# A change to a kernel

A Trainium2 kernel in raw Bass. Each change is traced through the code before it is run; then its result is given, and at the end why.

## The inputs

The reference program's inputs, by name, type and shape:

~~~text
L0_attn_x: float32 [16, 256, 128]
L0_attn_A_log: float32 [128, 16]
L0_attn_D_param: float32 [128]
L0_attn_W_bc: float32 [128, 32]
L0_attn_W_dt: float32 [128, 64]
L0_attn_W_dtproj: float32 [64, 128]
L0_attn_b_dtproj: float32 [128]
L0_ffn_gate_w: float32 [8, 128]
L0_ffn_w1: float32 [8, 128, 512]
L0_ffn_b1: float32 [8, 512]
L0_ffn_w2: float32 [8, 512, 128]
L0_ffn_b2: float32 [8, 128]
L1_attn_W_Q: float32 [128, 128]
L1_attn_W_K: float32 [128, 128]
L1_attn_W_V: float32 [128, 128]
L1_ffn_gamma: float32 [128]
L1_ffn_beta: float32 [128]
L1_ffn_Wg: float32 [8, 128]
L1_ffn_bg: float32 [8]
L1_ffn_W1: float32 [8, 512, 128]
L1_ffn_b1: float32 [8, 512]
L1_ffn_W2: float32 [8, 128, 512]
L1_ffn_b2: float32 [8, 128]
~~~

## The kernel

This version passes the check below. Parts that the changes do not touch are left out, as marked.

~~~python
from contextlib import ExitStack
import concourse.bass as bass
from concourse import mybir
ALU = mybir.AluOpType
ACT = mybir.ActivationFunctionType
AX_X = mybir.AxisListType.X
F32, F16, BF16 = mybir.dt.float32, mybir.dt.float16, mybir.dt.bfloat16
I32, U32 = mybir.dt.int32, mybir.dt.uint32
P = 128
SEQ, SLEN, D = 16, 256, 128
NTOK = SEQ * SLEN
TILES = NTOK // P
GROUPS = 8
TG = TILES // GROUPS
GC = TG * P
NS = 16
RANK = 64
NE = 8
HID = 512
HC = HID // P
HEADS, HD = 16, 8
LN_EPS = 1e-5
TOP_EPS = (1e-9, 1e-8)
BLOCKS = 72
TICKS = ((0, 7, 10, 11, 11, 11, 11, 11), (9,) * GROUPS)
LATE = 6
# ... lines 27 to 39 left out
XIN = 4
XR = 8
RR = 4
AHEAD = 4
PAIRS = 2 * TILES
# ... lines 45 to 47 left out
assert BLOCKS >= 2 * TILES + NE - 1 and all(sum(t) == BLOCKS for t in TICKS) and BLOCKS % XR == 0 and XR % 2 == 0 and BLOCKS % RR == 0
CLOSE = sum(TICKS[0][:-1]) + NS
class Steps:
    def __init__(self, eng, sem):
        self.eng, self.sem, self.n = eng, sem, 0
# ... lines 53 to 55 left out
    def wait(self):
        self.eng.wait_ge(self.sem, self.n)
    def seq(self, ins):
        self.done(ins)
        self.wait()
def build(nc, a, out):
    ctx = ExitStack()
    with ctx:
        def sb(name, shape, dt=F32):
            return ctx.enter_context(nc.sbuf_tensor(name, shape, dt))
        def ps(name, shape, dt=F32):
            return ctx.enter_context(nc.psum_tensor(name, shape, dt))
        def sem(name):
            return ctx.enter_context(nc.semaphore(name))
# ... lines 70 to 75 left out
        x = sb("x", [P, TILES, D])
        xT = sb("xT", [P, NTOK])
        big = sb("big", [P, NTOK])
        parts = sb("parts", [P, NTOK], BF16)
        decay = sb("decay", [P, NS, GC])
        c_ring = sb("c_ring", [P, 2, GC])
        work = sb("work", [P, 8, GC])
# ... lines 83 to 87 left out
        b1_parts = sb("b1_parts", [P, P], F16)
# ... lines 89 to 92 left out
        arena = sb("arena", [P, 9 * HID // 2])
        res = sb("res", [P, RR, D])
        b1 = sb("b1", [P, 2 * 2 * NE * HC])
        idf = sb("idf", [P, P])
        idh = sb("idh", [P, P], F16)
# ... lines 98 to 107 stand in the diff
        wqkv = sb("wqkv", [P, 3 * D])
        gb = sb("gb", [P, 2, D])
        cols = sb("cols", [P, 2 + NS])
        avec = sb("avec", [P, NS])
        bgate = sb("bgate", [P, NE])
        stats = sb("stats", [P, TILES, 6])
        mean = sb("mean", [P, TILES])
        vare = sb("vare", [P, TILES])
        rstd = sb("rstd", [P, TILES])
        ntmp = sb("ntmp", [P, TILES])
        more = sb("more", [P, TILES])
        logits = sb("logits", [P, TILES, NE])
        mask = sb("mask", [P, TILES * NE], BF16)
        count = sb("count", [P, P])
        count_h = sb("count_h", [P, P], BF16)
        row_f = sb("row_f", [P, 1])
        topw = sb("topw", [P, 2, TILES])
        pair_of = sb("pair_of", [P, BLOCKS], I32)
        row_of = sb("row_of", [P, BLOCKS], I32)
        eid = sb("eid", [1, BLOCKS], I32)
        pb = ps("pb", [P, 4, GC])
        ph = ps("ph", [P, 2, HID])
# ... lines 130 to 136 stand in the diff
        s_stage = [sem(f"s_stage{i}") for i in range(8)]
        s_rout = [sem(f"s_rout{i}") for i in range(2)]
        s_rhi, s_rlo = sem("s_rhi"), sem("s_rlo")
        s_zero = sem("s_zero")
        s_low1, s_high1, s_inv, s_idx = sem("s_low1"), sem("s_high1"), sem("s_inv"), sem("s_idx")
# ... lines 142 to 147 left out
        s_dve = sem("s_dve")
        s_const = sem("s_const")
        s_aexp = sem("s_aexp")
        s_avec = sem("s_avec")
        s_whi, s_wlo = sem("s_whi"), sem("s_wlo")
        s_var, s_rstd = sem("s_var"), sem("s_rstd")
        s_xn = sem("s_xn")
        s_xnT = sem("s_xnT")
# ... lines 156 to 162 stand in the diff
        s_delta = sem("s_delta")
        s_mask, s_rank = sem("s_mask"), sem("s_rank")
        s_expin, s_expout = sem("s_expin"), sem("s_expout")
        s_topw = sem("s_topw")
        s_slot = sem("s_slot")
        s_lows = sem("s_lows")
        s_bb = sem("s_bb")
        s_cT = sem("s_cT")
# ... lines 171 to 195 left out
        count_i, row_i = arena[:, 0:P].bitcast(I32), arena[:, P:P + 1].bitcast(I32)
        at_f = mask[:, :].bitcast(F32).rearrange("p (k q) -> p k q", k=2)
        var2, rstd2, tmp2 = (stats[:, :, :].rearrange("p t c -> p (t c)")[:, i * TILES:(i + 1) * TILES] for i in range(3))
        empty = stats[:, :, :].rearrange("p t c -> p (t c)")[:, 0:BLOCKS]
        hid_f = arena[:, 0:FR * HID].rearrange("p (r c) -> p r c", r=FR)
        hid = arena[:, 0:2 * HID].rearrange("p (r c) -> p r c", r=2)
# ... lines 202 to 204 left out
        tmp_a, tmp_b = (arena[:, 2 * HID + k * GC:2 * HID + (k + 1) * GC] for k in range(2))
        yT = work[:, 7, :]
        q_of, v_of = (work[:, 0, :], work[:, 7, :]), (work[:, 2, :], work[:, 6, :])
        work_all = work[:, :, :].rearrange("p a c -> p (a c)")
        xn = work_all.rearrange("p (t c) -> p t c", c=D)
# ... lines 210 to 220 stand in the diff
            return bass.ds(g * GC + t * P, P)
        def col(i):
            return bass.ds(i, 1)
        def ticks_of(l, g):
            return range(sum(TICKS[l][:g]), sum(TICKS[l][:g + 1]))
        def inverted_at(c):
            return 3 + 2 * c
        def po_of(l, b):
            return pb[:, 3, 0:D] if l == 1 and b % 2 else po[:, 0:D]
        def turned(par):
            return ph[:, 0, :] if par else py
        def logs(g):
            return tmp_b if g % 2 else tmp_a
        def results(l, i):
            return big[:, i * GC:(i + 1) * GC] if l else decay[:, i, :]
        def highs(e, c):
            for i in range(CHUNK):
                q = c * CHUNK + i
                ins = e.tensor_scalar(high_one[:, c % 2, i, :], count_h[:, 0:BLOCKS], at_f[:, 1, q:q + 1],
# ... lines 240 to 254 left out
        def tick_at(g, n):
            if g == GROUPS - 1:
                return CLOSE - NS + n
            first = LATE if g == 1 else 0
            here = ticks_of(0, g)
            for i, tick in enumerate(here):
                if n == first + (2 * i + 1) * (NS - first) // (2 * len(here)):
# ... lines 262 to 269 left out
            return of
        @block.sync
        def _(e):
            part = TILES // XIN
            for i in range(XIN):
# ... lines 275 to 285 stand in the diff
                      for k in range(2) for l in range(2)]
            small += [(gbc[:, 0:1], a["gamma"].rearrange("o d -> d o")), (gbc[:, 1:2], a["beta"].rearrange("o d -> d o"))]
            assert len(small) == SMALL
            for dst, src in small:
                e.dma_start(dst, src).then_inc(s_small, 16)
# ... lines 291 to 303 left out
            for dst, src in ((wqkv[:, :], a["wqkv"]), (gb[:, 0, :], a["gamma"].to_broadcast([P, D])),
                             (gb[:, 1, :], a["beta"].to_broadcast([P, D]))):
                e.dma_start(dst, src).then_inc(s_late, 16)
            for l in range(2):
                for g in range(GROUPS):
                    e.wait_ge(s_rlo, l * GROUPS + g + 1)
                    e.dma_start(rows_dram[l][g * GC:(g + 1) * GC, :].rearrange("(t p) c -> p t c", p=P),
                                rows[:, g % 2, :, :]).then_inc(s_rout[g % 2], 16)
                    if l == 0:
                        e.wait_ge(s_cT, g + 1)
                        e.dma_start(c_dram[:, group(g)], c_stage[112:128, g % 2, :]).then_inc(s_cst[g % 2], 16)
# ... lines 315 to 317 left out
                if l == 0:
# ... lines 319 to 322 left out
                    for g in range(GROUPS):
                        for n in range(NS):
# ... lines 325 to 329 left out
                            e.dma_start(c_row(at), c_dram[n:n + 1, group(g)].to_broadcast([P, GC]))\
# ... lines 331 to 335 left out
                for turn_ in range(0, GROUPS // BACK):
                    for q in range(BACK):
                        g = turn_ * BACK + q
                        e.wait_ge(s_x1, g + (1 + l * GROUPS))
                        for k in range(2):
                            e.dma_start(results(l, 2 * q + k).rearrange("p (t c) -> p t c", t=TG),
                                        res_dram[l][bass.ds(g * GC + k * NTOK, GC), :].rearrange(
                                            "(t p) c -> p t c", p=P)).then_inc(s_back[q], 16)
        @block.gpsimd
        def _(e):
            st = Steps(e, s_pool)
            e.memset(ones[:, :], 1.0)
            e.memset(idf[:, :], 0.0)
            e.memset(idh[:, :], 0.0)
            e.memset(upper[:, :], 1.0)
            e.memset(pick[:, :], 0.0)
            e.memset(chosen[:, :], 0.0)
            e.memset(b2_parts[:, :], 0.0)
            e.iota(count_i, pattern=[[1, P]], base=0, channel_multiplier=0)
            st.seq(e.iota(row_i, pattern=[[0, 1]], base=0, channel_multiplier=1))
            e.affine_select(out=idf[:, :], in_=idf[:, :], compare_op=ALU.not_equal, fill=1.0, base=0,
                            pattern=[[-1, P]], channel_multiplier=1)
            e.affine_select(out=idh[:, :], in_=idh[:, :], compare_op=ALU.not_equal, fill=1.0, base=0,
# ... lines 359 to 367 stand in the diff
            e.memset(eid[:, :], 0).then_inc(s_const, 1)
            e.wait_ge(s_small, 16 * SMALL)
            e.tensor_copy(b2_parts[0:2 * NE, :], b2_raw[0:2 * NE, :])
            st.seq(e.tensor_copy(b2_parts[64:64 + 2 * NE, :], b2_raw[64:64 + 2 * NE, :]))
            e.tensor_tensor(b2_parts[64:64 + 2 * NE, :], b2_raw[64:64 + 2 * NE, :], b2_parts[64:64 + 2 * NE, :],
                            ALU.subtract).then_inc(s_b2p, 1)
            e.wait_ge(s_b2p, 1)
            def rows_low(l, g):
                e.wait_ge(s_rhi, l * GROUPS + g + 1)
                hi, lo = (rows[:, g % 2, :, k * D:(k + 1) * D] for k in range(2))
                e.tensor_tensor(lo, (xf if l else xn)[:, g * TG:(g + 1) * TG, :], hi, ALU.subtract).then_inc(s_rlo, 1)
            for i in range(2 * NE):
# ... lines 380 to 382 left out
                sl = slice(i * HID, (i + 1) * HID)
                e.tensor_tensor(w1l[:, sl], stage[:, i % 8, 0:HID], w1h[:, sl], ALU.subtract).then_inc(s_wlo, 1)
            e.wait_ge(s_wlo, 2 * NE)
            e.memset(starts, 0.0).then_inc(s_zero, 1)
            for l in range(2):
# ... lines 388 to 405 left out
                def send(b):
                    e.wait_ge(s_res, l * BLOCKS + b + 1)
                    e.indirect_dma_start(res_dram[l], bass.IndirectOffsetOnAxis(pair_of[:, b:b + 1], 0),
                                         res[:, b % RR, :], None, bounds_check=NRES - 1,
# ... lines 410 to 430 left out
                    for b in range(AHEAD):
                        fetch(b)
                for tick in range(BLOCKS + DRAIN) if l else range(CLOSE, BLOCKS + DRAIN):
                    blocks_tick(tick)
        @block.scalar
# ... lines 436 to 446 stand in the diff
                e.wait_ge(s_back[q], g // BACK * 32 + (32 + l * (32 * GROUPS // BACK)))
                for t in range(TG):
                    at = results(l, 2 * q + 1)[:, t * D:(t + 1) * D]
                    ins = e.activation(at, at, ACT.Identity, scale=topw[:, 1, col(g * TG + t)])
                ins.then_inc(s_scl, 1)
# ... lines 452 to 476 stand in the diff
                        st.done(e.activation(logs(k), logs(k), ACT.Exp, scale=-1.0))
                    st.wait()
                    for k in (g - 1, g):
                        e.activation(logs(k), logs(k), ACT.Ln, bias=1.0).then_inc(s_soft, 1)
            def weights_high(i):
                e.wait_ge(s_stage[i % 8], 32 if i >= NE else 16)
                sl = slice(i * HID, (i + 1) * HID)
                e.copy(w1h[:, sl], stage[:, i % 8, 0:HID]).then_inc(s_whi, 1)
            def rows_high(l, g):
                if l == 0:
                    e.wait_ge(s_xn, g + 1)
                else:
                    e.wait_ge(s_gb, g + 1)
# ... lines 490 to 507 stand in the diff
            def decay_of(g, n):
                e.wait_ge(s_scan, g * NS + (n + 1))
                inner = [v.rearrange("p (s t) -> p s t", t=SLEN)[:, :, 1:SLEN] for v in (decay[:, n, :], big[:, group(g)])]
                e.activation(inner[0], inner[1], ACT.Exp, scale=avec[:, n:n + 1]).then_inc(s_a, 1)
            def block_in(l, b):
                pair = (l * BLOCKS + b) // 2
                e.wait_ge(s_xr, pair + 1)
                if pair >= 2:
                    e.wait_ge(s_l1, 2 * pair - 2)
                e.copy(xrT[:, pair % 2, :], px[:, 0:4 * D]).then_inc(s_xrout, 1)
            def block_gelu(l, b):
# ... lines 519 to 522 left out
                e.activation(hid_f[:, b % FR, :], ph[:, b % 2, :], ACT.Gelu).then_inc(s_gelu, 1)
            def block_out(l, b):
# ... lines 525 to 527 left out
                e.copy(res[:, b % RR, :], po_of(l, b)).then_inc(s_res, 1)
# ... lines 529 to 535 left out
            def lows(c):
# ... lines 537 to 539 left out
                for i in range(CHUNK):
                    q = c * CHUNK + i
                    ins = e.activation(low_one[:, c % 2, i, :], count_h[:, :], ACT.Abs, scale=-1.0,
                                       bias=at_f[:, 0, q:q + 1])
                st.seq(ins)
                one = low_one[:, c % 2, :, :].rearrange("p i c -> p (i c)")
                e.activation(one, one, ACT.Relu, scale=-1.0, bias=1.0).then_inc(s_lows, 1)
# ... lines 547 to 565 left out
            e.wait_ge(s_avec, 1)
            lows(0)
            for n in range(NS):
                decay_of(0, n)
            due = []
            for g in range(GROUPS):
                scan_group(g, due)
            e.wait_ge(s_const, 1)
# ... lines 574 to 580 stand in the diff
                                       bias=ntmp[:, col(g * TG + t)], scale=rstd[:, col(g * TG + t)])
                ins.then_inc(s_xn, 1)
# ... lines 583 to 589 stand in the diff
                    g = pair * 2 + par
                    e.wait_ge(s_xnT, g + (GROUPS + 1))
                    e.copy(xT[:, group(g)], turned(par)).then_inc(s_xT, 1)
                    normalise(g + 2)
            for g in range(GROUPS - 2, GROUPS):
                e.wait_ge(s_xnT, g + (GROUPS + 1))
                e.copy(xT[:, group(g)], turned(g % 2)).then_inc(s_xT, 1)
            def add_normalised(g):
                for t in range(TG):
                    ins = e.activation(x_all[:, tile(g, t)], x_all[:, tile(g, t)], ACT.Identity,
                                       bias=ntmp[:, col(g * TG + t)], scale=more[:, col(g * TG + t)])
# ... lines 601 to 605 left out
            def v_out(g):
# ... lines 607 to 609 left out
                e.copy(v_of[g % 2].rearrange("p (t c h) -> p t c h", t=TG, c=HD),
                       pb[:, 2, :].rearrange("p (t h c) -> p t c h", t=TG, c=HD)).then_inc(s_v, 1)
            def head_exps(g):
                for k, at in enumerate((q_of[g % 2], work[:, 1, :])):
                    e.wait_ge(s_qks, g * 2 + (k + 2))
                    e.activation(at, at, ACT.Exp).then_inc(s_qke, 1)
# ... lines 616 to 630 left out
            for g in range(GROUPS + 2):
                if g < GROUPS:
                    weight(1, g)
                if g >= 2:
                    e.wait_ge(s_x1, g - 2 + (GROUPS + BACK + 1))
                    e.dma_start(out[bass.ds((g - 2) * GC, GC), :].rearrange("(t p) d -> p t d", p=P),
                                x[:, bass.ds((g - 2) * TG, TG), :]).then_inc(s_out, 16)
            e.wait_ge(s_out, 16 * GROUPS)
        @block.tensor
# ... lines 640 to 646 stand in the diff
                ins.then_inc(s_xnT, 1)
            def gate_logits(l, g, src):
                for t in range(TG):
                    at = (g * TG + t) * NE
                    ins = e.matmul(po[:, at:at + NE], src[:, tile(g, t)], gate1[:, :] if l else gate[:, 0, :],
                                   start=True, stop=True)
                ins.then_inc(s_lg, 1)
            def ranks(l):
                e.wait_ge(s_mask, l + 1)
# ... lines 656 to 687 stand in the diff
                if at >= 3:
                    e.wait_ge(s_scan, NS + at - 2)
                spread(g, n, at % 3, s_bb, 0)
            def y_sum(g, n):
                at = g * NS + n
# ... lines 693 to 699 left out
                e.matmul(py, idf[:, :], product_row(g * NS + n), start=(n == 0), stop=(n == NS - 1))\
# ... lines 701 to 711 left out
            def block_up(l, b, expert):
# ... lines 713 to 718 left out
                e.matmul(ph[:, b % 2, :].rearrange("p (c t) -> p c t", c=HC), b1_parts[:, :],
                         chosen[:, bass.ds(en * HC + l * NE * HC, HC)].unsqueeze(2).to_broadcast([P, HC, P]),
                         start=True, stop=False)
                for c in range(HC):
                    w = bass.ds(en * HID + (l * NE * HID + c * P), P)
                    o = ph[:, b % 2, c * P:(c + 1) * P]
# ... lines 725 to 728 left out
            def block_down(l, b, expert):
# ... lines 730 to 735 left out
                e.matmul(o, chosen[:, bass.ds(en + l * NE, 1)].to_broadcast([P, P]), b2_parts[:, :],
# ... lines 737 to 756 left out
            def to_tokens(g):
                e.wait_ge(s_yT, g + 1)
                for t in range(TG):
                    ins = e.transpose(py[:, t * P:(t + 1) * P], yT[:, t * P:(t + 1) * P], idf[:, :])
                ins.then_inc(s_yTT, 1)
            def scan_group(g, expert):
                for n in range(NS):
# ... lines 764 to 770 left out
                    if n == LATE and g == 1:
                        e.wait_ge(s_b1p, 1)
# ... lines 773 to 795 left out
            for g in range(GROUPS):
# ... lines 797 to 800 left out
                if g > 0:
                    e.wait_ge(s_xT, g + GROUPS)
                    gate_logits(1, g - 1, xT)
            e.wait_ge(s_xT, 2 * GROUPS)
            gate_logits(1, GROUPS - 1, xT)
            e.wait_ge(s_late, 48)
            def head_products(g):
# ... lines 808 to 810 left out
                for t in range(TG):
                    for k in range(3):
                        ins = e.matmul(pb[:, k, t * D:(t + 1) * D], xT[:, tile(g, t)], wqkv[:, k * D:(k + 1) * D],
# ... lines 814 to 831 left out
        def _(e):
            st = Steps(e, s_dve)
            e.sem_inc(s_scan, NS)
            e.sem_inc(s_x1, BACK)
            for free in (s_delta, s_att, s_qks, s_tran):
                e.sem_inc(free, 1)
            def stats_of(src, g):
                for t in range(TG):
# ... lines 840 to 861 stand in the diff
                                          mean[:, col(g * TG + t)],
                                          rstd[:, col(g * TG + t)], ALU.subtract, ALU.mult)
                return ins
            def lows(l, c):
                if c >= 2:
# ... lines 867 to 869 left out
                for i in range(CHUNK if l else 0):
                    q = c * CHUNK + i
                    e.tensor_scalar(low_one[:, c % 2, i, :], count_h[:, :], at_f[:, 0, q:q + 1], None,
# ... lines 873 to 877 left out
                e.tensor_scalar(high_row[:, c % 2, :, :].rearrange("p i c -> p (i c)"),
                                high_one[:, c % 2, :, :].rearrange("p i c -> p (i c)"), 0.0, row_f[:, 0:1],
                                ALU.is_gt, ALU.mult).then_inc(s_low1, 1)
            def rows_at(l):
# ... lines 882 to 884 left out
                st.seq(e.scalar_tensor_tensor(out=pair_of[:, :], in0=v, scalar=float(-P), in1=empty,
                                              op0=ALU.add, op1=ALU.add))
                e.tensor_scalar(row_of[:, :], pair_of[:, :], NTOK - 1, None, ALU.bitwise_and).then_inc(s_idx, 1)
            def route(l):
                full, scratch = [P, TILES, NE], [0]
# ... lines 890 to 892 left out
                def tk(v):
                    return v.rearrange("p (t k) -> p t k", t=TILES)
                top, topi = tk(place(256)), tk(place(256).bitcast(U32))
                two, first, second, spare = tk(place(64)), tk(place(256)), tk(place(256)), tk(place(256))
                totals, upto, dest = tk(place(256)), tk(place(256)), tk(place(256))
                over, per, ends, base = (place(n) for n in (NE * TILES, NE, NE, NE))
# ... lines 899 to 902 left out
                sums, second_e = place(TILES), place(TILES)
                for t in range(TILES):
                    ins = e.max(top[:, t, :], logits[:, t, :])
                st.seq(ins)
                for t in range(TILES):
# ... lines 908 to 910 left out
                number = count[:, 0:NE].unsqueeze(1).to_broadcast(full)
                e.tensor_tensor(first, number, two[:, :, 0:1].to_broadcast(full), ALU.is_equal)
                st.seq(e.tensor_tensor(second, number, two[:, :, 1:2].to_broadcast(full), ALU.is_equal))
                e.tensor_tensor(tk(mask[:, :]), first, second, ALU.add).then_inc(s_mask, 1)
                e.tensor_tensor(logits[:, :, :], logits[:, :, :], top[:, :, 0:1].to_broadcast(full),
                                ALU.subtract).then_inc(s_expin, 1)
                e.wait_ge(s_rank, l + 1)
                rank, tot = tk(py[:, 0:TILES * NE]), tk(py[:, TILES * NE:2 * TILES * NE])
                st.seq(e.tensor_copy(totals, tot))
                for n in range(NE):
                    ins = e.tensor_tensor_scan(upto[:, :, n], ones[:, 0:TILES], totals[:, :, n], 0.0, ALU.mult, ALU.add)
                st.seq(ins)
                st.seq(e.tensor_scalar(base, upto[:, TILES - 1, :], 1.0 / P, None, ALU.mult))
                over3 = over.rearrange("p (k j) -> p k j", k=NE)
                st.seq(e.tensor_tensor(over3, base.unsqueeze(2).to_broadcast([P, NE, TILES]),
                                       count[:, 0:TILES].unsqueeze(1).to_broadcast([P, NE, TILES]), ALU.is_gt))
                st.seq(e.tensor_reduce(per, over3, AX_X, ALU.add))
                st.seq(e.tensor_tensor_scan(ends, ones[:, 0:NE], per, 0.0, ALU.mult, ALU.add))
                st.seq(e.tensor_tensor(base, ends, per, ALU.subtract))
                st.seq(e.tensor_scalar(base, base, float(P), None, ALU.mult))
                st.seq(e.tensor_tensor(dest, rank, upto, ALU.add))
                st.seq(e.tensor_tensor(dest, dest, totals, ALU.subtract))
                st.seq(e.tensor_tensor(dest, dest, base.unsqueeze(1).to_broadcast(full), ALU.add))
                for k, chosen in enumerate((first, second)):
                    st.seq(e.tensor_tensor(spare, chosen, dest, ALU.mult))
                    st.seq(e.tensor_reduce(slotf[:, k, :], spare, AX_X, ALU.add))
# ... lines 937 to 941 left out
                st.seq(e.tensor_tensor(hits3, count[0:1, 0:BLOCKS].unsqueeze(2).to_broadcast([1, BLOCKS, NE]),
                                       ends[0:1, :].unsqueeze(1).to_broadcast([1, BLOCKS, NE]), ALU.is_ge))
                st.seq(e.tensor_reduce(hit[0:1, :], hits3, AX_X, ALU.add))
# ... lines 945 to 948 left out
                e.tensor_reduce(sums, logits[:, :, :], AX_X, ALU.add)
                st.seq(e.tensor_tensor(spare, second, logits[:, :, :], ALU.mult))
                st.seq(e.tensor_reduce(second_e, spare, AX_X, ALU.add))
                st.seq(e.scalar_tensor_tensor(out=sums, in0=sums, scalar=TOP_EPS[l], in1=second_e,
                                              op0=ALU.mult, op1=ALU.add))
                st.seq(e.tensor_scalar(sums, sums, 1.0, None, ALU.add))
                st.seq(e.reciprocal(topw[:, 0, :], sums))
                e.tensor_tensor(topw[:, 1, :], topw[:, 0, :], second_e, ALU.mult).then_inc(s_topw, 1)
                e.wait_ge(s_topw, l + 1)
            def combine(l, turn_, q):
                g = turn_ * BACK + q
                e.wait_ge(s_back[q], turn_ * 32 + (32 + l * (32 * GROUPS // BACK)))
                for t in range(TG):
                    at = x_all[:, tile(g, t)]
                    ins = e.scalar_tensor_tensor(out=at, in0=results(l, 2 * q)[:, t * D:(t + 1) * D],
                                                 scalar=topw[:, 0, col(g * TG + t)], in1=at,
                                                 op0=ALU.mult, op1=ALU.add)
                st.seq(ins)
                e.wait_ge(s_scl, l * GROUPS + g + 1)
# ... lines 968 to 998 stand in the diff
                e.tensor_tensor(big[:, group(g)], big[:, group(g)], log, ALU.add).then_inc(s_delta, 1)
                st.seq(e.engine_nop())
# ... lines 1001 to 1010 stand in the diff
                g = pair * 2
                normalise(work_all, x_all, g + 2).then_inc(s_xn, 1)
                scan_input(g + 1)
                above_zero(g + 1)
                normalise(work_all, x_all, g + 3).then_inc(s_xn, 1)
                scan_input(g + 2)
# ... lines 1017 to 1026 stand in the diff
            route(0)
            def block_out(l, b):
                at = l * BLOCKS + b
                e.wait_ge(s_l2, at + 1)
                if at >= RR:
                    e.wait_ge(s_sent[b % RR], 16 * (at // RR))
                e.tensor_copy(res[:, b % RR, :], po[:, 0:D]).then_inc(s_res, 1)
# ... lines 1034 to 1037 left out
            def drive(g, n):
                at = g * NS + n
                e.wait_ge(s_bb, at + 1)
                e.tensor_tensor(pb[:, at % 3, :], dx, pb[:, at % 3, :], ALU.mult).then_inc(s_bx, 1)
            def scan(g, n):
# ... lines 1043 to 1049 left out
                e.tensor_tensor_scan(product_row(at), decay[:, n, :], pb[:, at % 3, :],
                                     0.0, ALU.mult, ALU.add).then_inc(s_scan, 1)
# ... lines 1052 to 1057 left out
            def join(at):
                e.wait_ge(s_prod, single(at - 1))
                e.wait_ge(s_second, pairs(at))
                e.tensor_tensor(product_row(at - 1), product_row(at - 1), product_row(at), ALU.add).then_inc(s_pair, 1)
            def begin_scan(g):
                st.seq(e.tensor_tensor(dx, big[:, group(g)], xT[:, group(g)], ALU.mult))
                drive(g, 0)
            def skip_in(g):
                e.wait_ge(s_ysum, single(g * NS + NS - 1))
                e.scalar_tensor_tensor(out=yT, in0=xT[:, group(g)], scalar=cols[:, 1:2], in1=py,
                                       op0=ALU.mult, op1=ALU.add).then_inc(s_yT, 1)
            def end_scan(g):
                e.wait_ge(s_yTT, g + 1)
                e.tensor_tensor(x_all[:, group(g)], x_all[:, group(g)], py, ALU.add).then_inc(s_att, 1)
# ... lines 1072 to 1103 left out
            begin_scan(0)
            for g in range(GROUPS):
                scan_group(g)
            for turn_ in range(0, GROUPS // BACK):
                for q in range(BACK):
# ... lines 1109 to 1115 stand in the diff
            st.seq(e.tensor_tensor(tmp2, rstd[:, :], rstd[:, :], ALU.mult))
# ... lines 1117 to 1123 stand in the diff
            st.seq(e.tensor_scalar(tmp2, tmp2, -0.5, 1.5, ALU.mult, ALU.add))
            st.seq(e.tensor_tensor(rstd2, rstd2, tmp2, ALU.mult))
            e.wait_ge(s_late, 48)
            def scaled(g):
                e.wait_ge(s_xn, g + (GROUPS + 1))
                for t in range(TG):
                    at, i = tile(g, t), g * TG + t
                    ins = e.scalar_tensor_tensor(out=big[:, at], in0=work_all[:, at], scalar=rstd2[:, i:i + 1],
                                                 in1=gb[:, 0, :], op0=ALU.mult, op1=ALU.mult)
                ins.then_inc(s_xf, 1)
            def shifted(g):
                e.wait_ge(s_xf, g + 1)
                v = big[:, group(g)].rearrange("p (t c) -> p t c", t=TG)
                e.tensor_tensor(v, v, gb[:, 1, :].unsqueeze(1).to_broadcast([P, TG, D]), ALU.add).then_inc(s_gb, 1)
# ... lines 1138 to 1143 left out
            st.seq(e.tensor_tensor(logits[:, :, :], po[:, 0:TILES * NE].rearrange("p (t k) -> p t k", t=TILES),
                                   rstd2.unsqueeze(2).to_broadcast([P, TILES, NE]), ALU.mult))
            st.seq(e.tensor_tensor(logits[:, :, :], logits[:, :, :],
                                   bgate[:, :].unsqueeze(1).to_broadcast([P, TILES, NE]), ALU.add))
# ... lines 1148 to 1154 left out
            def head_shift(g):
                psq = pb[:, 0, :].rearrange("p (c d) -> p c d", d=HD)
                psk = pb[:, 1, :].rearrange("p (t h d) -> p t d h", t=TG, d=HD)
# ... lines 1158 to 1160 left out
                e.tensor_tensor(q_of[g % 2].rearrange("p (c d) -> p c d", d=HD), psq,
                                qmax.unsqueeze(2).to_broadcast([P, TG * HEADS, HD]), ALU.subtract).then_inc(s_qks, 1)
                e.tensor_tensor(k_.rearrange("p (t d h) -> p t d h", t=TG, d=HD), psk,
                                kmax.rearrange("p (t d) -> p t d", t=TG).unsqueeze(3).to_broadcast(
                                    [P, TG, HD, HEADS]), ALU.subtract).then_inc(s_qks, 1)
            def head_state(g):
                e.wait_ge(s_qke, g * 2 + 2)
                e.wait_ge(s_v, g + 2)
                e.tensor_reduce(qsum, q_of[g % 2].rearrange("p (c d) -> p c d", d=HD), AX_X, ALU.add)
                st.seq(e.tensor_reduce(ksum, k_.rearrange("p (c h) -> p c h", h=HEADS), AX_X, ALU.add))
                e.reciprocal(qsum, qsum)
                st.seq(e.reciprocal(ksum, ksum))
                for t in range(TG):
                    heads_last = product[:, 0, t, :].rearrange("p (d c h) -> p d c h", d=HD, c=HD)
                    kt = k_[:, t * D:(t + 1) * D].rearrange("p (d h) -> p d h", d=HD).unsqueeze(2).to_broadcast(last)
                    vt = v_of[g % 2][:, t * D:(t + 1) * D].rearrange("p (c h) -> p c h", c=HD).unsqueeze(1)\
                        .to_broadcast(last)
                    st.seq(e.tensor_tensor(heads_last, kt, vt, ALU.mult))
                    st.done(e.tensor_reduce(raw[:, t * HD * HD:(t + 1) * HD * HD].rearrange("p (d c) -> p d c", c=HD),
                                            heads_last, AX_X, ALU.add))
                st.wait()
                e.tensor_tensor(t_[:, 0:TG * HD * HD].rearrange("p (t c d) -> p t d c", t=TG, d=HD),
                                raw.rearrange("p (t d c) -> p t d c", t=TG, d=HD),
                                ksum.rearrange("p (t d) -> p t d", t=TG).unsqueeze(3).to_broadcast(
                                    [P, TG, HD, HD]), ALU.mult).then_inc(s_tran, 1)
                e.wait_ge(s_tran, g + 2)
            def head_out(g):
                for t in range(TG):
                    qt = q_of[g % 2][:, t * D:(t + 1) * D].rearrange("p (h d) -> p h d", d=HD).unsqueeze(2)\
                        .to_broadcast(full)
                    tt = t_[:, t * HD * HD:(t + 1) * HD * HD].rearrange("p (c d) -> p c d", d=HD)\
                        .unsqueeze(1).to_broadcast(full)
                    st.seq(e.tensor_tensor(product[:, 1, t, :].rearrange("p (h c d) -> p h c d", d=HD, c=HD),
                                           qt, tt, ALU.mult))
                    st.done(e.tensor_reduce(o_[:, t * D:(t + 1) * D],
                                            product[:, 1, t, :].rearrange("p (c d) -> p c d", d=HD), AX_X, ALU.add))
                st.wait()
                o3 = o_.rearrange("p (c d) -> p c d", d=HD)
                st.seq(e.tensor_tensor(o3, o3, qsum.unsqueeze(2).to_broadcast([P, TG * HEADS, HD]), ALU.mult))
                e.tensor_tensor(x_all[:, group(g)], x_all[:, group(g)], o_, ALU.add).then_inc(s_att, 1)
# ... lines 1201 to 1210 left out
def kernel(**inputs):
# ... lines 1212 to 1218 left out
    arrays = {
        "x": v[L0 + "x"].reshape(NTOK, D), "A_log": v[L0 + "A_log"], "D_param": v[L0 + "D_param"].reshape(D, 1),
        "W_bc": v[L0 + "W_bc"], "W_dt": v[L0 + "W_dt"], "W_dtproj": v[L0 + "W_dtproj"],
        "b_dt": v[L0 + "b_dtproj"].reshape(D, 1), "gate_0": v["L0_ffn_gate_w"].T, "gate_1": v["L1_ffn_Wg"].T,
# ... lines 1223 to 1227 left out
        "bg": v["L1_ffn_bg"].reshape(1, NE), "w1_1": v["L1_ffn_W1"].transpose(0, 2, 1),
# ... lines 1229 to 1239 left out
~~~

## The check

Each version is built for the chip and then run in the instruction-level simulator with its race detector on. The run must end, and the outputs must be finite and agree with the reference within bounds. A version can fail by a data race, a semaphore race, a deadlock, NaN or inf, wrong values, a read of memory that it has not written, or a refusal by the build. The simulator fills memory that was never written with NaN and refuses most reads of bytes that still belong to an earlier tile.

## Change 1, to the kernel above

~~~diff
--- before.py
+++ after.py
@@ -98,10 +98,12 @@
         table = sb("table", [1, 1])
         upper = sb("upper", [P, P], BF16)
         ones = sb("ones", [P, P], BF16)
-        pick = sb("pick", [96, 2 * NS], BF16)
+        pick = sb("pick", [P, 2 * NS], BF16)
         wbc = sb("wbc", [P, P])
         wdt = sb("wdt", [P, RANK])
         wdp = sb("wdp", [RANK, D])
+        wdtT = sb("wdtT", [RANK, D])
+        wdelta = sb("wdelta", [P, D])
         gate = sb("gate", [P, 2, NE])
         gate1 = sb("gate1", [P, NE])
         gbc = sb("gbc", [P, 2])
@@ -130,7 +132,8 @@
         px = ps("px", [P, 2 * GC], F16)
         po = ps("po", [P, GC])
         s_x = [sem(f"s_xin{i}") for i in range(XIN)]
-        s_small = sem("s_small")
+        s_small, s_first = sem("s_small"), sem("s_first")
+        s_wt, s_wtc, s_wc, s_wcc = sem("s_wt"), sem("s_wtc"), sem("s_wc"), sem("s_wcc")
         s_late = sem("s_late")
         s_b1T, s_b1h, s_b1p, s_b2p = sem("s_b1T"), sem("s_b1h"), sem("s_b1p"), sem("s_b2p")
         s_w2 = sem("s_w2")
@@ -156,7 +159,6 @@
         s_xT = sem("s_xT")
         s_lg = sem("s_lg")
         s_bc, s_parts = sem("s_bc"), sem("s_parts")
-        s_low, s_lowout = sem("s_low"), sem("s_lowout")
         s_pre = sem("s_pre")
         s_abs, s_relu = sem("s_abs"), sem("s_relu")
         s_soft = sem("s_soft")
@@ -210,11 +212,12 @@
         x_all = x[:, :, :].rearrange("p t c -> p (t c)")
         xf = big[:, :].rearrange("p (t c) -> p t c", t=TILES)
         logits_all = logits[:, :, :].rearrange("p t k -> p (t k)")
-        low = res[:, :, :].rearrange("p r c -> p (r c)")[0:RANK, 0:GC]
         product = decay_all.rearrange("p (k t c) -> p k t c", k=2, t=TG)
         py = pb[:, 3, :]
         c_stage = xrow[:, :, :].rearrange("p r c -> p (r c)").bitcast(F32).rearrange("p (k c) -> p k c", k=2)
-        SMALL = 22
+        SMALL = 12
+        FIRST = 10
+        PART = TILES // XIN
         def group(g):
             return bass.ds(g * GC, GC)
         def tile(g, t):
@@ -275,11 +278,7 @@
                 e.dma_start(x[:, i * part:(i + 1) * part, :],
                             a["x"][i * part * P:(i + 1) * part * P, :].rearrange("(t p) d -> p t d", p=P))\
                     .then_inc(s_x[i], 16)
-            small = [(wbc[:, 32 * q:32 * q + 32], a["W_bc"]) for q in range(4)]
-            small += [(wdt[:, :], a["W_dt"]), (wdp[:, :], a["W_dtproj"]), (gate[:, 0, :], a["gate_0"]),
-                      (gate[:, 1, :], a["gate_1"]), (cols[:, 0:1], a["b_dt"]),
-                      (cols[:, 1:2], a["D_param"]), (cols[:, 2:2 + NS], a["A_log"]),
-                                            (bgate[:, :], a["bg"].to_broadcast([P, NE]))]
+            small = [(gate[:, 1, :], a["gate_1"]), (bgate[:, :], a["bg"].to_broadcast([P, NE]))]
             small += [(b1[:, (2 * k + l) * NE * HC:(2 * k + l + 1) * NE * HC], a[f"b1_{l}"])
                       for k in range(2) for l in range(2)]
             small += [(b2_raw[64 * k + l * NE:64 * k + (l + 1) * NE, :], a[f"b2_{l}"].rearrange("o (n d) -> (o n) d", n=NE))
@@ -359,9 +358,9 @@
                             pattern=[[-1, P]], channel_multiplier=1)
             e.affine_select(out=upper[:, :], in_=upper[:, :], compare_op=ALU.is_gt, fill=0.0, base=0,
                             pattern=[[1, P]], channel_multiplier=-1)
-            for q in range(3):
+            for first in (0, 64, 96):
                 st.seq(e.affine_select(out=pick[:, :], in_=pick[:, :], compare_op=ALU.not_equal, fill=1.0,
-                                       base=-32 * q, pattern=[[-1, 2 * NS]], channel_multiplier=1))
+                                       base=-first, pattern=[[-1, 2 * NS]], channel_multiplier=1))
             for k in range(2):
                 st.seq(e.affine_select(out=chosen[:, :], in_=chosen[:, :], compare_op=ALU.not_equal, fill=1.0,
                                        base=-64 * k, pattern=[[-1, 2 * NE * HC]], channel_multiplier=1))
@@ -436,11 +435,16 @@
         def _(e):
             st = Steps(e, s_act)
             e.sem_inc(s_v, 1)
-            e.wait_ge(s_small, 16 * SMALL)
-            e.activation(avec[:, :], cols[:, 2:2 + NS], ACT.Exp).then_inc(s_aexp, 1)
-            def rstd_of(n):
+            first = [(wdt[:, :], a["W_dt"]), (wdp[:, :], a["W_dtproj"])]
+            first += [(wbc[:, 32 * q:32 * q + 32], a["W_bc"]) for q in range(4)]
+            first += [(gate[:, 0, :], a["gate_0"]), (cols[:, 0:1], a["b_dt"]), (cols[:, 1:2], a["D_param"]),
+                      (cols[:, 2:2 + NS], a["A_log"])]
+            assert len(first) == FIRST
+            for dst, src in first:
+                e.dma_start(dst, src).then_inc(s_first, 16)
+            def rstd_of(n, tiles):
                 e.wait_ge(s_var, n)
-                e.activation(rstd[:, :], vare[:, :], ACT.Sqrt).then_inc(s_rstd, 1)
+                e.activation(rstd[:, tiles], vare[:, tiles], ACT.Sqrt).then_inc(s_rstd, 1)
             def weight(l, g):
                 q = g % BACK
                 e.wait_ge(s_topw, l + 1)
@@ -452,25 +456,25 @@
             def gate_exp(n):
                 e.wait_ge(s_expin, n)
                 e.activation(logits_all, logits_all, ACT.Exp).then_inc(s_expout, 1)
-            rstd_of(1)
+            rstd_of(1, slice(0, PART))
+            e.wait_ge(s_wt, 1)
+            e.copy(wdtT[:, :], pb[0:RANK, 2, 0:P]).then_inc(s_wtc, 1)
+            e.wait_ge(s_wc, 1)
+            e.copy(wdelta[:, :], pb[:, 2, 2 * P:3 * P]).then_inc(s_wcc, 1)
             def channels_out(g):
                 e.wait_ge(s_xnT, g + 1)
                 e.copy(xT[:, group(g)], py).then_inc(s_xT, 1)
-            def low_out(g):
-                e.wait_ge(s_low, g + 1)
-                if g > 0:
-                    e.wait_ge(s_pre, g)
-                e.copy(low, pb[0:RANK, 2, :]).then_inc(s_lowout, 1)
             def c_out(g):
+                e.wait_ge(s_parts, g + 1)
                 e.wait_ge(s_bc, g + 1)
                 if g >= 2:
                     e.wait_ge(s_cst[g % 2], 16 * (g // 2))
-                e.copy(c_stage[96:128, g % 2, :], pb[96:128, 1, :]).then_inc(s_cT, 1)
+                e.copy(c_stage[96:128, g % 2, :], pb[96:128, 1 + g % 2, :]).then_inc(s_cT, 1)
             def softplus(g):
                 e.wait_ge(s_pre, g + 1)
                 if g >= 2:
                     e.wait_ge(s_delta, g)
-                e.activation(logs(g), ph[:, 0, :], ACT.Abs, bias=cols[:, 0:1]).then_inc(s_abs, 1)
+                e.activation(logs(g), ph[:, g % 2, :], ACT.Abs, bias=cols[:, 0:1]).then_inc(s_abs, 1)
                 if g % 2:
                     e.wait_ge(s_abs, g + 1)
                     for k in (g - 1, g):
@@ -490,18 +494,20 @@
                 if g >= 2:
                     e.wait_ge(s_rout[g % 2], 16 * (g // 2 + l * GROUPS // 2))
                 e.copy(rows[:, g % 2, :, 0:D], (xf if l else xn)[:, g * TG:(g + 1) * TG, :]).then_inc(s_rhi, 1)
-            e.wait_ge(s_b1T, 1)
-            e.copy(b1_parts[:, :], pb[:, 0, 0:P]).then_inc(s_b1h, 1)
             channels_out(0)
+            rstd_of(2, slice(PART, TILES))
             for g in range(GROUPS):
+                if g == 2:
+                    e.wait_ge(s_b1T, 1)
+                    e.copy(b1_parts[:, :], pb[:, 0, 0:P]).then_inc(s_b1h, 1)
                 rows_high(0, g)
-                low_out(g)
-                c_out(g)
                 weights_high(2 * g)
                 if g + 1 < GROUPS:
                     channels_out(g + 1)
                 softplus(g)
+                c_out(g)
                 weights_high(2 * g + 1)
+            e.activation(avec[:, :], cols[:, 2:2 + NS], ACT.Exp).then_inc(s_aexp, 1)
             gate_exp(1)
             def table_for(function):
                 st.seq(e.activation(table[:, :], avec[0:1, 0:1], function))
@@ -574,7 +580,7 @@
             st.seq(e.activation(table[:, :], idf[0:1, 0:1], ACT.Sqrt))
             for g in range(GROUPS):
                 weight(0, g)
-            rstd_of(2)
+            rstd_of(3, slice(0, TILES))
             def normalise(g):
                 for t in range(TG):
                     ins = e.activation(work_all[:, tile(g, t)], x_all[:, tile(g, t)], ACT.Identity,
@@ -583,7 +589,7 @@
             e.wait_ge(s_norm, 1)
             normalise(0)
             normalise(1)
-            e.wait_ge(s_var, 3)
+            e.wait_ge(s_var, 4)
             e.activation(rstd2, var2, ACT.Sqrt).then_inc(s_rstd, 1)
             for pair in range(0, GROUPS // 2 - 1):
                 for par in range(2):
@@ -640,7 +646,7 @@
         def _(e):
             e.sem_inc(s_qkv, 1)
             e.wait_ge(s_const, 1)
-            e.wait_ge(s_small, 16 * SMALL)
+            e.wait_ge(s_first, 16 * FIRST)
             def to_channels(src, g, dst=py):
                 for t in range(TG):
                     ins = e.transpose(dst[:, t * P:(t + 1) * P], src[:, tile(g, t)], idf[:, :])
@@ -656,32 +662,33 @@
                 e.matmul(py[:, 0:TILES * NE], upper[:, :], mask[:, :], start=True, stop=True)
                 e.matmul(py[:, TILES * NE:2 * TILES * NE], ones[:, :], mask[:, :], start=True, stop=True)\
                     .then_inc(s_rank, 1)
-            e.transpose(pb[:, 0, 0:P], b1[:, :], idf[:, :])
-            e.matmul(pb[:, 0, P:P + NE], gbc[:, 1:2].to_broadcast([P, P]), gate[:, 1, :], start=True, stop=True)\
-                .then_inc(s_b1T, 1)
+            e.transpose(pb[0:RANK, 2, 0:P], wdt[:, :], idf[:, :]).then_inc(s_wt, 1)
+            e.wait_ge(s_wtc, 1)
+            e.matmul(pb[:, 2, 2 * P:3 * P], wdtT[:, :], wdp[:, :], start=True, stop=True).then_inc(s_wc, 1)
             e.wait_ge(s_xn, 1)
             to_channels(work_all, 0)
+            e.wait_ge(s_wcc, 1)
             for g in range(GROUPS):
+                if g == 2:
+                    e.wait_ge(s_small, 16 * SMALL)
+                    e.transpose(pb[:, 0, 0:P], b1[:, :], idf[:, :])
+                    e.matmul(pb[:, 0, P:P + NE], gbc[:, 1:2].to_broadcast([P, P]), gate[:, 1, :], start=True, stop=True)\
+                        .then_inc(s_b1T, 1)
                 e.wait_ge(s_xT, g + 1)
-                if g > 0:
-                    e.wait_ge(s_lowout, g)
-                e.matmul(pb[0:RANK, 2, :], wdt[:, :], xT[:, group(g)], start=True, stop=True).then_inc(s_low, 1)
-                if g > 0:
-                    e.wait_ge(s_parts, g)
-                    e.wait_ge(s_cT, g)
-                e.matmul(pb[:, 1, :], wbc[:, :], xT[:, group(g)], start=True, stop=True).then_inc(s_bc, 1)
+                if g >= 2:
+                    e.wait_ge(s_relu, g - 1)
+                    e.wait_ge(s_parts, g - 1)
+                    e.wait_ge(s_cT, g - 1)
+                e.matmul(ph[:, g % 2, :], wdelta[:, :], xT[:, group(g)], start=True, stop=True).then_inc(s_pre, 1)
+                e.matmul(pb[:, 1 + g % 2, :], wbc[:, :], xT[:, group(g)], start=True, stop=True).then_inc(s_bc, 1)
                 gate_logits(0, g, xT)
                 if g + 1 < GROUPS:
                     e.wait_ge(s_xn, g + 2)
                     to_channels(work_all, g + 1)
-                e.wait_ge(s_lowout, g + 1)
-                if g > 0:
-                    e.wait_ge(s_relu, g)
-                e.matmul(ph[:, 0, :], wdp[:, :], low, start=True, stop=True).then_inc(s_pre, 1)
             ranks(0)
             e.wait_ge(s_slot, 1)
             def spread(g, n, bank, ready, c):
-                e.matmul(pb[:, bank, :], pick[:, c + n:c + n + 1].to_broadcast([96, P]), parts[0:96, group(g)],
+                e.matmul(pb[:, bank, :], pick[:, c + n:c + n + 1].to_broadcast([P, P]), parts[:, group(g)],
                          start=True, stop=True).then_inc(ready, 1)
             def b_row(g, n):
                 at = g * NS + n
@@ -840,22 +847,22 @@
                     ins = e.bn_stats(stats[:, bass.ds(g * TG + t, 1), :].rearrange("p a c -> p (a c)"),
                                      src[:, tile(g, t)])
                 return ins
-            def moments(n):
-                m_even, q_even, m_odd, q_odd = (stats[:, :, i] for i in (1, 2, 4, 5))
-                e.tensor_tensor(mean[:, :], m_even, m_odd, ALU.add)
-                st.seq(e.tensor_tensor(ntmp[:, :], m_even, m_odd, ALU.subtract))
-                st.seq(e.tensor_tensor(ntmp[:, :], ntmp[:, :], ntmp[:, :], ALU.mult))
-                st.seq(e.tensor_tensor(vare[:, :], q_even, q_odd, ALU.add))
-                e.tensor_scalar(mean[:, :], mean[:, :], 0.5, None, ALU.mult)
-                st.seq(e.tensor_scalar(vare[:, :], vare[:, :], 1.0 / D, LN_EPS, ALU.mult, ALU.add))
-                e.scalar_tensor_tensor(out=vare[:, :], in0=ntmp[:, :], scalar=0.25, in1=vare[:, :],
-                                       op0=ALU.mult, op1=ALU.add).then_inc(s_var, 1)
+            def moments(n, tiles):
+                m_even, q_even, m_odd, q_odd = (stats[:, tiles, i] for i in (1, 2, 4, 5))
+                m, v, r, tmp = (s[:, tiles] for s in (mean, vare, rstd, ntmp))
+                e.tensor_tensor(m, m_even, m_odd, ALU.add)
+                st.seq(e.tensor_tensor(tmp, m_even, m_odd, ALU.subtract))
+                st.seq(e.tensor_tensor(tmp, tmp, tmp, ALU.mult))
+                st.seq(e.tensor_tensor(v, q_even, q_odd, ALU.add))
+                e.tensor_scalar(m, m, 0.5, None, ALU.mult)
+                st.seq(e.tensor_scalar(v, v, 1.0 / D, LN_EPS, ALU.mult, ALU.add))
+                e.scalar_tensor_tensor(out=v, in0=tmp, scalar=0.25, in1=v, op0=ALU.mult, op1=ALU.add).then_inc(s_var, 1)
                 e.wait_ge(s_rstd, n)
-                st.seq(e.reciprocal(rstd[:, :], rstd[:, :]))
-                st.seq(e.tensor_tensor(ntmp[:, :], rstd[:, :], rstd[:, :], ALU.mult))
-                st.seq(e.tensor_tensor(ntmp[:, :], ntmp[:, :], vare[:, :], ALU.mult))
-                st.seq(e.tensor_scalar(ntmp[:, :], ntmp[:, :], -0.5, 1.5, ALU.mult, ALU.add))
-                st.seq(e.tensor_tensor(rstd[:, :], rstd[:, :], ntmp[:, :], ALU.mult))
+                st.seq(e.reciprocal(r, r))
+                st.seq(e.tensor_tensor(tmp, r, r, ALU.mult))
+                st.seq(e.tensor_tensor(tmp, tmp, v, ALU.mult))
+                st.seq(e.tensor_scalar(tmp, tmp, -0.5, 1.5, ALU.mult, ALU.add))
+                st.seq(e.tensor_tensor(r, r, tmp, ALU.mult))
             def normalise(dst, src, g):
                 for t in range(TG):
                     ins = e.tensor_scalar(dst[:, tile(g, t)], src[:, tile(g, t)],
@@ -968,31 +975,24 @@
                 e.tensor_tensor(x_all[:, group(g)], x_all[:, group(g)], results(l, 2 * q + 1), ALU.add)\
                     .then_inc(s_x1, 1)
                 e.wait_ge(s_x1, g + (BACK + 1 + l * GROUPS))
-            for i in range(XIN):
+            def arrived(i):
                 e.wait_ge(s_x[i], 16)
                 for g in range(i * GROUPS // XIN, (i + 1) * GROUPS // XIN):
                     st.done(stats_of(x_all, g))
+            arrived(0)
             st.wait()
-            moments(1)
-            e.wait_ge(s_const, 1)
-            e.tensor_copy(row_f[:, :], row_i)
-            e.tensor_copy(count_h[:, :], count_i)
-            st.seq(e.tensor_copy(count[:, :], count_i))
-            e.wait_ge(s_aexp, 1)
-            e.tensor_scalar(avec[:, :], avec[:, :], -1.0, None, ALU.mult).then_inc(s_avec, 1)
+            moments(1, slice(0, PART))
             def scan_input(g):
                 e.wait_ge(s_bc, g + 1)
-                pg, left = parts[0:96, group(g)], hid[0:96, 0, :]
-                st.seq(e.tensor_copy(pg, pb[0:96, 1, :]))
-                e.tensor_tensor(left, pb[0:96, 1, :], pg, ALU.subtract).then_inc(s_parts, 1)
+                src, left = pb[:, 1 + g % 2, :], hid[:, 0, :]
+                st.seq(e.tensor_copy(parts[:, group(g)], src))
+                e.tensor_tensor(left[64:128, :], src[64:128, :], parts[64:128, group(g)], ALU.subtract).then_inc(s_parts, 1)
                 e.wait_ge(s_parts, g + 1)
-                e.tensor_copy(parts[32:64, group(g)], hid[32:64, 0, :])
-                st.seq(e.tensor_copy(parts[64:96, group(g)], hid[64:96, 0, :]))
-                st.seq(e.tensor_tensor(hid[64:96, 0, :], hid[64:96, 0, :], parts[64:96, group(g)], ALU.subtract))
-                st.seq(e.tensor_copy(parts[64:96, group(g)], hid[64:96, 0, :]))
+                st.seq(e.tensor_copy(parts[64:128, group(g)], left[64:128, :]))
+                st.seq(e.tensor_tensor(parts[96:128, group(g)], left[96:128, :], parts[96:128, group(g)], ALU.subtract))
             def above_zero(g):
                 e.wait_ge(s_abs, g + 1)
-                e.tensor_scalar(big[:, group(g)], ph[:, 0, :], cols[:, 0:1], 0.0, ALU.add, ALU.max).then_inc(s_relu, 1)
+                e.tensor_scalar(big[:, group(g)], ph[:, g % 2, :], cols[:, 0:1], 0.0, ALU.add, ALU.max).then_inc(s_relu, 1)
             def soft(g, log):
                 e.wait_ge(s_soft, g + 1)
                 e.wait_ge(s_relu, g + 1)
@@ -1001,10 +1001,14 @@
             AHEAD = 2
             for g in range(AHEAD):
                 normalise(work_all, x_all, g).then_inc(s_xn, 1)
-            e.wait_ge(s_b1h, 1)
-            e.tensor_tensor(b1_parts[64:128, :], pb[64:128, 0, 0:P], b1_parts[64:128, :], ALU.subtract)
-            e.tensor_tensor(bgate[:, :], bgate[:, :], pb[:, 0, P:P + NE], ALU.add)
-            e.tensor_scalar(gate1[:, :], gate[:, 1, :], gbc[:, 0:1], None, ALU.mult).then_inc(s_b1p, 1)
+            for i in range(1, XIN):
+                arrived(i)
+            st.wait()
+            e.wait_ge(s_const, 1)
+            e.tensor_copy(row_f[:, :], row_i)
+            e.tensor_copy(count_h[:, :], count_i)
+            st.seq(e.tensor_copy(count[:, :], count_i))
+            moments(2, slice(PART, TILES))
             scan_input(0)
             above_zero(0)
             for pair in range(0, GROUPS // 2 - 1):
@@ -1017,10 +1021,17 @@
                 for k in range(2):
                     soft(g + k, logs(k))
                 above_zero(g + 2)
+                if pair == 0:
+                    e.wait_ge(s_b1h, 1)
+                    e.tensor_tensor(b1_parts[64:128, :], pb[64:128, 0, 0:P], b1_parts[64:128, :], ALU.subtract)
+                    e.tensor_tensor(bgate[:, :], bgate[:, :], pb[:, 0, P:P + NE], ALU.add)
+                    e.tensor_scalar(gate1[:, :], gate[:, 1, :], gbc[:, 0:1], None, ALU.mult).then_inc(s_b1p, 1)
             scan_input(GROUPS - 1)
             above_zero(GROUPS - 1)
             for g in (GROUPS - 2, GROUPS - 1):
                 soft(g, logs(g))
+            e.wait_ge(s_aexp, 1)
+            e.tensor_scalar(avec[:, :], avec[:, :], -1.0, None, ALU.mult).then_inc(s_avec, 1)
             e.wait_ge(s_rlo, GROUPS)
             e.wait_ge(s_lg, GROUPS)
             st.seq(e.tensor_copy(logits_all, po[:, 0:TILES * NE]))
@@ -1109,7 +1120,7 @@
                     combine(0, turn_, q)
                     st.done(stats_of(x_all, turn_ * BACK + q))
             st.wait()
-            moments(2)
+            moments(3, slice(0, TILES))
             e.tensor_scalar(more[:, :], rstd[:, :], 1.0, None, ALU.add)
             e.scalar_tensor_tensor(out=ntmp[:, :], in0=mean[:, :], scalar=-1.0, in1=rstd[:, :],
                                    op0=ALU.mult, op1=ALU.mult).then_inc(s_norm, 1)
@@ -1117,7 +1128,7 @@
             st.seq(e.scalar_tensor_tensor(out=tmp2, in0=vare[:, :], scalar=-LN_EPS, in1=tmp2,
                                           op0=ALU.add, op1=ALU.mult))
             e.tensor_scalar(var2, tmp2, LN_EPS, None, ALU.add).then_inc(s_var, 1)
-            e.wait_ge(s_rstd, 3)
+            e.wait_ge(s_rstd, 4)
             st.seq(e.reciprocal(rstd2, rstd2))
             st.seq(e.tensor_tensor(tmp2, rstd2, rstd2, ALU.mult))
             st.seq(e.tensor_tensor(tmp2, tmp2, var2, ALU.mult))
~~~

### Trace

1. The hunks, in order.
- SBUF: `pick` grows from 96 to P rows; `wdtT` [64,128] and `wdelta` [128,128] are new.
- Semaphores: `s_first`, `s_wt`, `s_wtc`, `s_wc`, `s_wcc` added; `s_low`, `s_lowout` removed.
- View `low` removed; SMALL=12, FIRST=10, PART=8.
- Sync: ten small loads leave its list.
- GpSimd: the ones in `pick` start at rows 0, 64, 96.
- ACT: ten loads issued there; `rstd_of` takes tiles; copies to `wdtT` and `wdelta`; `low_out` gone; `c_out` and `softplus` alternate banks; loop reordered; `b1_parts` copy moves to g==2; `avec` moves to the end.
- Later ACT: `rstd_of(3)`, `s_var` 4.
- PE: weight product through pb bank 2; the loop uses ph banks 0/1 and pb banks 1/2; b1 transpose at g==2; `spread` contracts 128 rows.
- DVE: `moments(n, tiles)`, `arrived`, new `scan_input`, moved constants, b1 work after pair 0, late `avec`, `moments(3)`, `s_rstd` 4.

2. Load counts. `small` holds gate_1 and bg (2), b1 (4), b2 (4), gbc (2) = 12. `first` holds wdt, wdp, four wbc, gate_0, b_dt, D_param, A_log = 10. Both asserts hold. The waits ask for the full 192 and 160, so no partial DMA count is trusted. Issuing from ACT is an ordinary HWDGE path.

3. Does each reader see its loads? PE waits `s_first` 160 before reading wdt, wdp, wbc and gate 0. ACT never waits `s_first`; it reads `cols` in `softplus`, but has waited `s_wt` 1, which PE raises after its own `s_first` wait. DVE reads `cols[:, 0:1]` in `above_zero` after `s_abs`. gate_1, gbc, b1 and bgate: PE waits `s_small` at g==2, raises `s_b1T`, ACT raises `s_b1h`, and DVE waits for that. GpSimd keeps its own `s_small` wait for b2_raw. All reads are covered.

4. Weight product. `e.transpose(pb[0:RANK, 2, 0:P], wdt, idf)` turns [128,64] into [64,128]. ACT copies it to `wdtT`, raising `s_wtc`. The matmul then forms wdtT.T @ wdp = W_dt·W_dtproj, [128,128], in columns 256:384 of the same bank. PE waits `s_wtc` before that write, so ACT's read does not collide. ACT waits `s_wc`, copies and raises `s_wcc`; PE waits for it before the loop. Bank 2 is next written at g=1, safely. wdelta.T @ xT equals the old two-step product, with only fp32 rounding changed.

5. Start-up cycle? DVE `arrived(0)` covers groups 0 and 1, tiles 0..7, which matches slice(0,8). It raises `s_var` 1; ACT `rstd_of(1)` answers, then takes the two weight copies, which need only PE, `s_const` and `s_first`. DVE normalises groups 0 and 1 (tiles 0..7), PE transposes group 0, ACT runs `channels_out(0)`, then `rstd_of(2)` waiting `s_var` 2. DVE reaches `moments(2)` with no need of anything later on ACT. Tiles 8..31 of mean, vare, rstd and ntmp are disjoint from those in use. Later counts are 3, 3, 4, 4 for var and rstd, matching ACT's 3 and 4. No cycle.

6. Does moving the constants lose `count_i`? It lies in arena columns 0:128, which `hid[:, 0, :]` overwrites. The three copies, the last through `st.seq`, precede `scan_input(0)`, the first writer of `left`. Closed.

7. Banks in the group loop. Group g uses ph[g%2] and pb[1+g%2].
- g=0 and g=1: no waits, fresh banks (bank 2 closed in step 4).
- g=2: `s_relu` 1, `s_parts` 1, `s_cT` 1 mean that group 0 is finished by DVE and by ACT.
- g=4: 3, 3, 3, so group 2 is finished.
- g=7: 6, 6, 6, so group 5 is finished.
`s_relu` follows `s_abs`, so ACT's ph read precedes it. For pb, ACT `c_out` waits `s_parts` g+1, raised by DVE's last PSUM read, `left[64:128] = src - parts`; the earlier PSUM copy is under `st.seq`. DVE and ACT never share that bank in time.

8. Loop progress, by hand. DVE `scan_input(0)` needs `s_bc` 1: available. `above_zero(0)` needs `s_abs` 1: ACT first does rows_high(0), weights_high(0), channels_out(1); the last needs `s_xn` 2, already given. Then c_out(0) needs `s_parts` 1. Pair 0: normalise(2); scan_input(1); above_zero(1) needs softplus(1), behind channels_out(2), which needs `s_xn` 3: given. normalise(3); scan_input(2) needs PE g=2 with counts 1, 1, 1 and `s_xT` 3: met. soft(0), soft(1) raise `s_delta` from 1 to 3, so softplus(2) (needs 2) and softplus(3) (needs 3) go. above_zero(2) needs softplus(2), behind channels_out(3), which needs `s_xn` 4: given. The pair 0 wait on `s_b1h` needs ACT at the start of g=2: already reached.
Pair 1: above_zero(3) needs channels_out(4), hence `s_xn` 5, given by normalise(4). Last: groups 6 and 7 repeat this without a further normalise.

9. Sync's c path. c_out(2) needs `s_cst[0]` 16, from sync's g=0 turn, which needs `s_rlo` 1 and `s_cT` 1. rows_high(3) needs sync's g=1 rows DMA, after `s_cT` 1, which c_out(0) supplied, and after `s_rlo` 2, whose `rows_high(1)` is past. The move of c_out behind softplus adds no backward dependence here. The stage-refill waits and GpSimd's lines 380 to 382 are left out; they are untouched.

10. Three-way split. Rows 0:32 hold the high part. For rows 64:128, left = src − high, parts = bf16(left), then for 96:128 parts = left − parts. The wbc copies make rows 64+n and 96+n the same channel, so they hold middle and low parts. Pick column n has ones at n, 64+n and 96+n; rows 32:63 are zero against finite parts. The sum is right. Each dependent op is separated by `st.seq` or the `s_parts` wait. The in-place bf16 subtraction is elementwise at identical addresses. Start partitions are 64 and 96, equal between the two inputs. Rows 0:63 of `left` are never read. C stays at rows 112:128.

11. Can spread overwrite bank 2 while ACT still runs c_out(7)? PE only waits `s_cT` 6 in the loop. However, c_out(7) now precedes `avec`'s Exp on ACT, whose queue is strict FIFO (the Trainium skill's PSUM page), raising `s_aexp`. DVE waits `s_aexp` 1 before route(0) raises `s_mask`, and PE's ranks(0) waits for `s_mask`. The chain closes it, and bank 1 with it.

12. b1 bank 0: PE writes at g==2, ACT reads, DVE reads after `s_b1h`; PE next writes bank 0 in spread, behind `s_mask`. The consumer of `b1_parts` waits `s_b1p`. `avec`: the ACT `table_for` reads come after gate_exp(1), which waits `s_expin`, raised by DVE behind its avec write; decay_of follows `s_avec`.

13. Space: growth is 1 KiB per partition and a total cannot be formed from the printed lines. Semaphores grow by three net. Lines outside the diff that might still name `low` are not shown.

14. Weighing: no fault was found. The riskiest access is spread's write to bank 2 against c_out(7), closed by `e.wait_ge(s_aexp, 1)` before `s_mask`. Residual doubt lies in rounding of the merged weight and in unseen space. The forecast is a pass.

Verdict before the run: it passes the check (chance of passing: 87 in 100).

### Result

The version passed the check. It also gave the right result on a Trainium2 chip.

## Why change 1 passed

A near version failed with a data race:

~~~text
PsumBankConflict: PSUM bank conflict (core 0): DVE READ(pb) and the earlier Activation READ(pb) both use PSUM bank 1, partitions 96-127, and nothing orders them: the earlier instruction is Activation instruction #17 and engine DVE is only synchronized with Activation instructions through #15.
Prior Instruction I-2127 : ACT TensorCopy wait:S[s_bc]>=1 out=[dt.float32@xrow_set+98304:[[1024, 32], [1, 512]]] in=[dt.float32@pb_set+197120:[[2048, 32], [1, 512]]]  update:S[s_cT]++1
Current Instruction I-18800 : DVE TensorCopy wait:S[s_bc]>=1 out=[dt.bfloat16@parts_set:[[4096, 128], [1, 512]]] in=[dt.float32@pb_set+512:[[2048, 128], [1, 512]]]  update:S[s_dve]++1
~~~

From that version to this one:

~~~diff
--- before.py
+++ after.py
@@ -466,4 +466,5 @@
                 e.copy(xT[:, group(g)], py).then_inc(s_xT, 1)
             def c_out(g):
+                e.wait_ge(s_parts, g + 1)
                 e.wait_ge(s_bc, g + 1)
                 if g >= 2:
@@ -501,9 +502,9 @@
                     e.copy(b1_parts[:, :], pb[:, 0, 0:P]).then_inc(s_b1h, 1)
                 rows_high(0, g)
-                c_out(g)
                 weights_high(2 * g)
                 if g + 1 < GROUPS:
                     channels_out(g + 1)
                 softplus(g)
+                c_out(g)
                 weights_high(2 * g + 1)
             e.activation(avec[:, :], cols[:, 2:2 + NS], ACT.Exp).then_inc(s_aexp, 1)
~~~

The riskiest place is the sharing of `pb[:, 1 + g % 2, :]`. DVE reads all 128 partitions of it in `st.seq(e.tensor_copy(parts[:, group(g)], src))`, then partitions 64-127 in the `left` subtraction. ACT reads partitions 96-127 in `c_out`. PE's `s_bc` releases both engines, so it does not order them against each other.

In the near version `c_out` waited for `s_bc` but not for `s_parts`. The message names that pair: ACT I-2127 and DVE I-18800, both reading bank 1, partitions 96-127, both waiting `S[s_bc]>=1`, with nothing between them.

This version adds `e.wait_ge(s_parts, g + 1)`. The increment sits on the subtraction, DVE's last read of that bank for the group, and the copy before it has completed through `st.seq`. ACT therefore starts after both.

The next writer is held as well: PE waits `s_parts` and `s_cT` at g - 1 before group g reuses the bank.

The rule comes from the message and from the Trainium skill's PSUM page: two different engines may not access one bank and quadrant at once, reads against reads included. Moving `c_out` behind `softplus(g)` does not create this order; the wait does. That the move only shortens a stall is likely, not run.

The trace in hindsight. The forecast was right. Step 7 decided it: `c_out` waits `s_parts` g+1, raised on DVE's last read of the bank, so ACT and DVE are ordered; that is exactly the pair the near version left open. Step 14 ranked `spread` against `c_out(7)` as riskiest, while the near run broke at the pair closed in step 7. Step 9 left the stage-refill waits and GpSimd's lines open, and step 13 left the space total and any remaining use of `low` open; the build and run settle these. The chip run gave the right result, so the rounding of the merged weight, doubted in step 14, stayed within bounds there.

To carry over. When a change puts two engines' reads of one PSUM bank and quadrant behind the same producer semaphore, check that one reader is also ordered after the other reader's last access, for instance by a wait for an increment on it.
